# Start-up order of phase A (weight casts, first layer norms, transposes), the softmax tail of phase A attention, and the denominator round trip of phase B

A Trainium2 kernel in raw Bass for eight cores, reviewed for correctness before it was run.

## The reference

~~~python
import numpy as np
import jax
import jax.numpy as jnp
def _softmax(x, axis=-1):
    return jax.nn.softmax(x, axis=axis)
def _gelu(x):
    return jax.nn.gelu(x, approximate=True)
def _silu(x):
    return jax.nn.silu(x)
def _sigmoid(x):
    return jax.nn.sigmoid(x)
def _layernorm(x, axis=-1, eps=1e-5):
    m = jnp.mean(x, axis=axis, keepdims=True)
    v = jnp.var(x, axis=axis, keepdims=True)
    return (x - m) / jnp.sqrt(v + eps)
def _scatter_add(tgt, idx, src, axis=0):
    return tgt.at[idx].add(src)
def _segment_sum(src, seg, n):
    return jax.ops.segment_sum(src, seg, n)
kernel_name = 'mk_hybrid_d1_jaxref_1024_71bbf6'
def setup_inputs(seed: int = 0):
    np.random.seed(seed)
    _w = jnp.asarray
    def _L0_attn_a_setup():
        import jax, jax.numpy as jnp
        import numpy as np
        D_ATT_IN = 1024
        NUM_HEADS = 16
        D_Q = 64
        D_V = 64
        D_MODEL = 1024
        def _trunc_normal(key, shape, std):
            return jax.random.truncated_normal(key, -3.0, 3.0, shape, dtype=jnp.float32) * std
        key = jax.random.key(seed)
        k_x, k_q, k_k, k_v, k_o = jax.random.split(key, 5)
        def init_w(k, out_f, in_f):
            s = np.sqrt(2.0 / (in_f + out_f))
            return _trunc_normal(k, (out_f, in_f), s)
        return {'in_features': jax.random.normal(k_x, (4, 2048, D_ATT_IN), dtype=jnp.float32), 'w_q': init_w(k_q, NUM_HEADS * D_Q, D_ATT_IN), 'w_k': init_w(k_k, NUM_HEADS * D_Q, D_ATT_IN), 'w_v': init_w(k_v, NUM_HEADS * D_V, D_ATT_IN), 'w_o': init_w(k_o, D_MODEL, NUM_HEADS * D_V)}
    _L0_attn_a_in = _L0_attn_a_setup()
    def _L0_attn_b_setup():
        import jax, jax.numpy as jnp
        import numpy as np
        N_EMBD = 1024
        N_HEAD = 16
        HEAD_SIZE = 64
        LN_EPS = 0.001
        key = jax.random.key(seed)
        ks = jax.random.split(key, 7)
        B, S, D, H, E = (4, 2048, N_EMBD, N_HEAD, HEAD_SIZE)
        x = jax.random.normal(ks[0], (B, S, D), dtype=jnp.float32)
        scale = 1.0 / np.sqrt(D)
        Wq = jax.random.normal(ks[1], (H, D, E), dtype=jnp.float32) * scale
        Wk = jax.random.normal(ks[2], (H, D, E), dtype=jnp.float32) * scale
        Wv = jax.random.normal(ks[3], (H, D, E), dtype=jnp.float32) * scale
        Wo = jax.random.normal(ks[4], (H * E, D), dtype=jnp.float32) * scale
        gamma = jnp.ones((D,), dtype=jnp.float32)
        beta = jnp.zeros((D,), dtype=jnp.float32)
        return {'x': x, 'Wq': Wq, 'Wk': Wk, 'Wv': Wv, 'Wo': Wo, 'gamma': gamma, 'beta': beta}
    _L0_attn_b_in = _L0_attn_b_setup()
    def _L0_ffn_setup():
        import jax, jax.numpy as jnp
        import numpy as np
        D_MODEL = 1024
        M = 64
        INNER = 16
        key = jax.random.key(seed)
        ks = jax.random.split(key, 9)
        def init(k, shape, fan_in):
            bound = 1.0 / np.sqrt(fan_in)
            return jax.random.uniform(k, shape, jnp.float32, -bound, bound)
        x = jax.random.normal(ks[0], (16, 4096, D_MODEL), dtype=jnp.float32)
        Win = init(ks[1], (D_MODEL, M), D_MODEL)
        bin_ = init(ks[2], (M,), D_MODEL)
        W1 = init(ks[3], (M, INNER), 1)
        b1 = init(ks[4], (M, INNER), 1)
        W2 = init(ks[5], (M, INNER), INNER)
        b2 = init(ks[6], (M,), INNER)
        Wout = init(ks[7], (M, D_MODEL), M)
        bout = init(ks[8], (D_MODEL,), M)
        return {'x': x, 'Win': Win, 'bin_': bin_, 'W1': W1, 'b1': b1, 'W2': W2, 'b2': b2, 'Wout': Wout, 'bout': bout}
    _L0_ffn_in = _L0_ffn_setup()
    _d = {
        "L0_attn_a_in_features": _L0_attn_a_in["in_features"],
        "L0_attn_a_w_q": _L0_attn_a_in["w_q"],
        "L0_attn_a_w_k": _L0_attn_a_in["w_k"],
        "L0_attn_a_w_v": _L0_attn_a_in["w_v"],
        "L0_attn_a_w_o": _L0_attn_a_in["w_o"],
        "L0_attn_b_Wq": _L0_attn_b_in["Wq"],
        "L0_attn_b_Wk": _L0_attn_b_in["Wk"],
        "L0_attn_b_Wv": _L0_attn_b_in["Wv"],
        "L0_attn_b_Wo": _L0_attn_b_in["Wo"],
        "L0_attn_b_gamma": _L0_attn_b_in["gamma"],
        "L0_attn_b_beta": _L0_attn_b_in["beta"],
        "L0_ffn_Win": _L0_ffn_in["Win"],
        "L0_ffn_bin_": _L0_ffn_in["bin_"],
        "L0_ffn_W1": _L0_ffn_in["W1"],
        "L0_ffn_b1": _L0_ffn_in["b1"],
        "L0_ffn_W2": _L0_ffn_in["W2"],
        "L0_ffn_b2": _L0_ffn_in["b2"],
        "L0_ffn_Wout": _L0_ffn_in["Wout"],
        "L0_ffn_bout": _L0_ffn_in["bout"],
    }
    _x0 = _d["L0_attn_a_in_features"]
    _d["L0_attn_a_in_features"] = jax.random.normal(jax.random.fold_in(jax.random.key(seed), 1), (8, 4096, 1024), dtype=_x0.dtype)
    del _x0
    return _d
def reference(L0_attn_a_in_features, L0_attn_a_w_q, L0_attn_a_w_k, L0_attn_a_w_v, L0_attn_a_w_o, L0_attn_b_Wq, L0_attn_b_Wk, L0_attn_b_Wv, L0_attn_b_Wo, L0_attn_b_gamma, L0_attn_b_beta, L0_ffn_Win, L0_ffn_bin_, L0_ffn_W1, L0_ffn_b1, L0_ffn_W2, L0_ffn_b2, L0_ffn_Wout, L0_ffn_bout):
    def _L0_attn_a_ref(in_features, w_q, w_k, w_v, w_o):
        import jax, jax.numpy as jnp
        import numpy as np
        D_ATT_IN = 1024
        NUM_HEADS = 16
        D_Q = 64
        D_V = 64
        D_MODEL = 1024
        def _trunc_normal(key, shape, std):
            return jax.random.truncated_normal(key, -3.0, 3.0, shape, dtype=jnp.float32) * std
        q = jnp.einsum('oi,bsi->bso', w_q, in_features)
        k = jnp.einsum('oi,bsi->bso', w_k, in_features)
        v = jnp.einsum('oi,bsi->bso', w_v, in_features)
        s = in_features.shape[-2]
        scores = jnp.einsum('bqd,bkd->bqk', q, k) / jnp.sqrt(jnp.asarray(k.shape[-1], q.dtype))
        causal = jnp.tril(jnp.ones((s, s), dtype=bool))
        scores = jnp.where(causal[None, :, :], scores, -jnp.inf)
        att = jax.nn.softmax(scores, axis=-1)
        ctx = jnp.einsum('bqk,bkd->bqd', att, v)
        return jnp.einsum('oi,bsi->bso', w_o, ctx)
    def _L0_attn_b_ref(x, Wq, Wk, Wv, Wo, gamma, beta):
        import jax, jax.numpy as jnp
        import numpy as np
        N_EMBD = 1024
        N_HEAD = 16
        HEAD_SIZE = 64
        LN_EPS = 0.001
        B, S, D = x.shape
        H, _, E = Wq.shape
        q = jnp.einsum('bsd,hde->bhse', x, Wq)
        k = jnp.einsum('bsd,hde->bhse', x, Wk)
        v = jnp.einsum('bsd,hde->bhse', x, Wv)
        scores = jnp.einsum('bhse,bhte->bhst', q, k)
        causal = jnp.tril(jnp.ones((S, S), dtype=bool))
        scores = jnp.where(causal, scores / jnp.sqrt(jnp.float32(E)), jnp.float32(-jnp.inf))
        attn = jax.nn.softmax(scores, axis=-1)
        out = jnp.einsum('bhst,bhte->bhse', attn, v)
        heads = out.transpose(0, 2, 1, 3).reshape(B, S, H * E)
        y = x + heads @ Wo
        mu = jnp.mean(y, axis=-1, keepdims=True)
        var = jnp.mean(jnp.square(y - mu), axis=-1, keepdims=True)
        y = (y - mu) * jax.lax.rsqrt(var + LN_EPS) * gamma + beta
        return y
    def _L0_ffn_ref(x, Win, bin_, W1, b1, W2, b2, Wout, bout):
        import jax, jax.numpy as jnp
        import numpy as np
        D_MODEL = 1024
        M = 64
        INNER = 16
        s = jnp.einsum('btd,dm->btm', x, Win) + bin_
        h = jax.nn.relu(s[..., None] * W1 + b1)
        g = jnp.einsum('btmh,mh->btm', h, W2) + b2
        out = jnp.einsum('btm,md->btd', g, Wout) + bout
        return out
    x = L0_attn_a_in_features
    x = x + _L0_attn_a_ref(_layernorm(x, axis=-1), L0_attn_a_w_q, L0_attn_a_w_k, L0_attn_a_w_v, L0_attn_a_w_o)
    x = x + _L0_ffn_ref(_layernorm(x, axis=-1), L0_ffn_Win, L0_ffn_bin_, L0_ffn_W1, L0_ffn_b1, L0_ffn_W2, L0_ffn_b2, L0_ffn_Wout, L0_ffn_bout)
    x = x + _L0_attn_b_ref(_layernorm(x, axis=-1), L0_attn_b_Wq, L0_attn_b_Wk, L0_attn_b_Wv, L0_attn_b_Wo, L0_attn_b_gamma, L0_attn_b_beta)
    x = x + _L0_ffn_ref(_layernorm(x, axis=-1), L0_ffn_Win, L0_ffn_bin_, L0_ffn_W1, L0_ffn_b1, L0_ffn_W2, L0_ffn_b2, L0_ffn_Wout, L0_ffn_bout)
    return x
~~~

## The kernel before

This version passed the check below.

Parts that the change does not touch are left out, as marked.

~~~python
import numpy as np
import concourse.bass as bass
import concourse.mybir as mybir
from concourse.bass_utils import run_bass_kernel_spmd
from contextlib import ExitStack
F32 = mybir.dt.float32
BF16 = mybir.dt.bfloat16
AF = mybir.ActivationFunctionType
ALU = mybir.AluOpType
AXX = mybir.AxisListType.X
S, DM = 4096, 1024
NH = 16
NQA, QA = 16, 256
NQ2 = 8
LN_EPS = 1e-5
LNB_EPS = 1e-3
SHIFT = 60.0
ENGS = ("sync", "gpsimd", "tensor", "vector", "scalar")
ATTACH = ("gpsimd", "vector", "scalar")
class Sem:
    __slots__ = ("h", "n")
    def __init__(self, h):
        self.h = h
        self.n = 0
class Prog:
# ... lines 26 to 41 left out
    def finalize(self):
        awaited = {}
        for eng in ENGS:
            for ent in self.streams[eng]:
                if ent[0] == "wait":
                    _, sem, v = ent
                    awaited.setdefault(id(sem), set()).add(v)
        rank = {}
        for eng in ENGS:
# ... lines 51 to 57 left out
        for eng in ENGS:
            seen = {}
            held = None
            for ent in self.streams[eng]:
                if ent[0] == "op":
# ... lines 63 to 70 left out
                    if held is not None:
# ... lines 72 to 76 left out
                        held = None
                    def emit(e, b=build, a=att, k=k, h=sem.h if k else None):
                        ins = b(e)
                        if a is not None:
# ... lines 81 to 105 left out
def make_ctx(nc, p, EN, dsem, dr, alloc):
# ... lines 107 to 119 left out
    cx.order = 0
    def defer(delay, fn, token=None):
        cx.order += 1
        cx.put_off.append((cx.clock + delay, cx.order, fn, token))
# ... lines 124 to 137 left out
    cx.next_off = next_off
    def DL(delay, out, in_, sem, *after, eng="sync"):
        sem.n += 16
        tok = (sem, sem.n)
# ... lines 142 to 214 left out
    cx.new_rings = new_rings
    def bank():
        i = cx.f_n % len(cx.FB)
        cx.f_n += 1
# ... lines 219 to 273 left out
    def ffn(tiles, u, ready, engs, stored):
# ... lines 275 to 324 left out
        def stack():
# ... lines 326 to 338 left out
            yield 0.45
        def outp(t, oh):
            i, bk, free = bank()
            mm = E("tensor", lambda e_: e_.matmul(
# ... lines 343 to 368 left out
class Filler:
    def __init__(self, cx, main, chain=()):
        self.cx = cx
        self.main = list(main)
# ... lines 373 to 419 left out
def emit_phase_a(p, cx, alloc, psum):
    E, D, dsem, dr = cx.E, cx.D, cx.dsem, cx.dr
    bank, affine = cx.bank, cx.affine
    XT = alloc("XT", [128, 8, S], BF16)
    V = alloc("Va", [128, 32, DM], BF16)
    M = alloc("Ma", [128, 8, DM], BF16)
    G = alloc("Ga", [128, 8, DM], BF16)
# ... lines 427 to 437 left out
    SB = [psum("SA0"), psum("SA1")]
    AVB = [[psum(f"AV{t}{h}") for h in range(2)] for t in range(2)]
# ... lines 440 to 446 left out
    pair_free = [[], []]
    def load_pair(c, src):
        k = c % 2
        toks = pair_free[k]
# ... lines 451 to 466 left out
    def xt_tile(c, t):
        r0 = c * QA + t * 128
        return XT[:, :, r0:r0 + 128]
    def v_piece(c, t, oh):
        kt = 2 * c + t
        i, bk, free = bank()
# ... lines 473 to 481 left out
        cx.f_free[i] = ev
        v_ok[(kt, oh)] = ev
        yield 0.22
    def q_piece(c, jc):
        i, bk, free = bank()
        for ic in range(8):
            mm = E("tensor", lambda e_, ic=ic: e_.matmul(
                bk[:, 0:QA], M[:, ic, jc * 128:(jc + 1) * 128],
                XT[:, ic, c * QA:(c + 1) * QA],
                start=(ic == 0), stop=(ic == 7)), *(xt_ok[c] + [free] + m_ok))
            if ic % 2 and ic < 7:
                yield 0.22
        ev = E("scalar", lambda e_: e_.activation(
            qb[:, c % 2, jc, :], bk[:, 0:QA], AF.Copy, scale=1.0 / 32.0),
            mm, q_free[c % 2])
        cx.f_free[i] = ev
        q_ok[c] = ev
        yield 0.22
    def norm_sq(c, g):
        return E("vector", lambda e_: e_.tensor_tensor(
            sq, qb[:, c % 2, 4 * g:4 * g + 4, :],
            qb[:, c % 2, 4 * g:4 * g + 4, :], ALU.mult), q_ok[c], sq_free[0])
    def norm_mm(c, g, tok):
        i, bk, free = bank()
        for h in range(4):
            mm = E("tensor", lambda e_, h=h: e_.matmul(
                bk[:, 0:QA], ones128, sq[:, h, :], start=(h == 0), stop=(h == 3)),
                tok, free)
        sq_free[0] = mm
        k = 2 * (c % 2) + g
        a = E("vector", lambda e_: e_.reduce_max(
            nmx[:, k:k + 1], bk[:, 0:QA], axis=AXX), mm)
        cx.f_free[i] = a
        return a
    def norm_fin(c, a):
        k = c % 2
        s_ = E("vector", lambda e_: e_.tensor_tensor(
            cc[:, k:k + 1], nmx[:, 2 * k:2 * k + 1], nmx[:, 2 * k + 1:2 * k + 2],
            ALU.add), a)
        b = E("scalar", lambda e_: e_.activation(
            cc[:, k:k + 1], cc[:, k:k + 1], AF.Ln, bias=cx.epsn,
            scale=1024.0 * 1.02), s_, k_const)
        d = E("scalar", lambda e_: e_.activation(
            cc[:, k:k + 1], cc[:, k:k + 1], AF.Exp, scale=0.5), b)
        neg_ok[c] = E("vector", lambda e_: e_.tensor_scalar(
            negC[:, k:k + 1], cc[:, k:k + 1], -1.0, SHIFT, ALU.mult, ALU.add),
            d, negc_free[k])
    def v_pieces(c):
        return [(1.75, lambda t=t, oh=oh: v_piece(c, t, oh))
                for t in range(2) for oh in range(2)]
    def q_pieces(c):
        return [(0.9, lambda jc=jc: q_piece(c, jc)) for jc in range(8)]
    def norm_pieces(c):
# ... lines 535 to 544 left out
        return [(0.0, lambda: sq_(0)), (0.45, lambda: mm_(0)), (0.0, lambda: sq_(1)),
                (0.45, lambda: mm_(1)), (0.0, fin)]
    def main_pieces(c, with_q=True):
        v, n = v_pieces(c), norm_pieces(c)
        if not with_q:
            return n[0:1] + v[0:1] + n[1:3] + v[1:2] + n[3:] + v[2:]
        q = q_pieces(c)
        return (q[0:4] + n[0:1] + q[4:6] + n[1:2] + q[6:8] + n[2:3] + v[0:1] + n[3:]
                + v[1:])
    def t_pieces(c):
        k = c % 2
        st = {}
        def stats():
            st["a"] = cx.ln_stats(pair(c), 0, [x_in_ok[c]])
            yield 0.0
        def rstd():
# ... lines 561 to 571 left out
        def refill():
            pair_free[k] = [st[0][1], st[1][1]]
            if c >= 2:
                x_res_ok[c - 2] = load_pair(c - 2, dr["x"])
            yield 0.0
        return [(0.0, stats, 0.0), (0.0, rstd, 2.6), (0.0, lambda: aff(0), 1.0),
                (0.0, lambda: aff(1), 0.0), (0.85, lambda: tr(0), 1.4),
                (0.85, lambda: tr(1), 0.2), (0.0, refill, 0.0)]
    def f_pieces(c):
# ... lines 581 to 595 left out
            yield 0.0
        def lnb_out(t):
            i, tok = affine(pair(c)[t], 1, t, st["r"])
            r0 = c * QA + t * 128
            cx.lnt_free[i] = D("sync", dr["b_scr"][r0:r0 + 128, :], lnt[:, i, :],
                               bst[i], tok)
            st["a"] = tok
            yield 0.0
        def again():
            pair_free[k] = [st["o"], st["a"]]
            if c + 4 < NQA:
                x_in_ok[c + 4] = load_pair(c + 4, dr["x"])
            elif c + 2 < NQA:
                x_res_ok[c + 2] = load_pair(c + 2, dr["x"])
            yield 0.0
        return cx.ffn(pair(c), 1, lambda: [x1_ok[c]], ("vector", "scalar"), stored) + [
            (0.0, lnb, 0.3), (0.0, lnb_rstd, 2.8), (0.0, lambda: lnb_out(0), 1.0),
            (0.0, lambda: lnb_out(1), 0.3), (0.0, again, 0.5)]
    s_bank_free = [None, None]
    s_count = [0]
    exp_end, act_end = [0.0, 0.0], [0.0]
    av_free = [[None, None], [None, None]]
    att_free = [[] for _ in range(4)]
    asum_free = [None]
    def attention(c, fill, reserve):
        kcs = [2 * c, 2 * c + 1] + list(range(2 * c))
        n = len(kcs)
        base = s_count[0]
        s_count[0] += n
        par = c % 2
        at = {}
        total = fill.total
        q_last = [None]
        def s_step(i):
            kc = kcs[i]
            qo = 128 if kc == 2 * c + 1 else 0
            g = base + i
            bk = SB[g % 2]
            for jc in range(8):
                mm = E("tensor", lambda e_, jc=jc: e_.matmul(
                    bk[:, qo:QA], XT[:, jc, kc * 128:(kc + 1) * 128],
                    qb[:, par, jc, qo:QA], start=(jc == 0), stop=(jc == 7)),
                    q_ok[c], s_bank_free[g % 2], *xt_ok[c])
            q_last[0] = mm
            cx.tick(max(0.0, exp_end[g % 2] - cx.clock) + 0.88 * (QA - qo) / QA)
            act_end[0] = exp_end[g % 2] = max(act_end[0], cx.clock + 0.15) + 0.42
            sl = g % 4
            a = att[:, sl, :]
            ex = E("scalar", lambda e_: e_.activation(
                a[:, qo:QA], bk[:, qo:QA], AF.Exp, bias=negC[:, par:par + 1]),
                mm, neg_ok[c], *att_free[sl])
            s_bank_free[g % 2] = ex
            negc_free[par] = ex
            tok = ex
            if kc >= 2 * c:
                mo = 128 * (kc - 2 * c)
                tok = E("gpsimd", lambda e_: e_.affine_select(
                    out=a[:, mo:mo + 128], in_=a[:, mo:mo + 128],
                    compare_op=ALU.is_ge, fill=0.0, base=0,
                    pattern=[[1, 128]], channel_multiplier=-1), ex)
            at[i] = tok
        def av_step(i):
            kc = kcs[i]
            sl = (base + i) % 4
            tok = at[i]
            a = att[:, sl, :]
            qo = 128 if kc == 2 * c + 1 else 0
            if i == 0:
                ad = E("vector", lambda e_: e_.tensor_copy(asum, a), tok, asum_free[0])
            else:
                ad = E("vector", lambda e_: e_.tensor_tensor(
                    asum[:, qo:QA], asum[:, qo:QA], a[:, qo:QA], ALU.add),
                    tok, at["sum"])
            at["sum"] = ad
            for t in range(2):
                if kc == 2 * c + 1 and t == 0:
                    continue
                end = n - 1 if (c > 0 or t == 1) else 0
                for oh in range(2):
                    mm = E("tensor", lambda e_, t=t, oh=oh, end=end: e_.matmul(
                        AVB[t][oh], att[:, sl, t * 128:(t + 1) * 128],
                        V[:, kc, oh * 512:(oh + 1) * 512],
                        start=(i == 0), stop=(i == end)),
                        tok, av_free[t][oh] if i == 0 else None, v_ok[(kc, oh)])
            cx.tick(0.86 if kc != 2 * c + 1 else 0.43)
            att_free[sl] = [mm, ad]
            at["av"] = mm
        s_step(0)
        s_step(1)
        fill.run(reserve)
        for i in range(n):
            if i + 2 < n:
                s_step(i + 2)
            left = max(1, n - 1)
            fill.run(reserve + (total - reserve) * min(1.0, (i + 1) / left))
            av_step(i)
        fill.rest()
        q_free[par] = q_last[0]
        fi, fb, ffree = bank()
        for t in range(2):
            dm = E("tensor", lambda e_, t=t: e_.matmul(
                fb[:, t:t + 1], asum[:, t * 128:(t + 1) * 128],
                onesf, start=True, stop=True), at["sum"], ffree, k_const)
        asum_free[0] = dm
        d1 = E("vector", lambda e_: e_.tensor_scalar(
            den, fb[:, 0:2], 1e-37, None, ALU.max), dm)
        cx.f_free[fi] = d1
        d2 = E("vector", lambda e_: e_.reciprocal(rec, den), d1)
        for t in range(2):
            for oh in range(2):
                sl = slice(oh * 512, (oh + 1) * 512)
                ev = E("vector", lambda e_, t=t, oh=oh, sl=sl: e_.scalar_tensor_tensor(
                    xp[:, par, t, sl], AVB[t][oh], rec[:, t:t + 1],
                    xp[:, par, t, sl], ALU.mult, ALU.add),
                    at["av"], d2, x_res_ok[c])
                av_free[t][oh] = ev
        x1_ok[c] = ev
    for c in (0, 1):
        x_in_ok[c] = load_pair(c, dr["x"])
    wq_t = [XT[:, k, 2048:3072] for k in range(8)]
    wk_t = [XT[:, k, 3072:4096] for k in range(8)]
    wv_t = [XT[:, k, 1024:2048] for k in range(8)]
    wo_t = [V[:, 24 + k, :] for k in range(8)]
    wsem = [dsem(f"wst{i}") for i in range(12)]
    stg_free = [None] * 12
    order = []
    for k in range(8):
        order += [("wq_a", k, wq_t[k]), ("wk_a", k, wk_t[k])]
    for k in range(8):
        order += [("wv_a", k, wv_t[k]), ("wo_a", k, wo_t[k])]
    loads = {}
    def issue(i):
        nm, k, dst = order[i]
        s = i % 12
        loads[i] = D("sync", wstg(s), dr[nm][k * 128:(k + 1) * 128, :], wsem[s],
                     stg_free[s])
    def cast(i):
        nm, k, dst = order[i]
        s = i % 12
        if i % 2:
            tok = E("vector", lambda e_: e_.tensor_copy(dst, wstg(s)), loads[i])
        else:
            tok = E("scalar", lambda e_: e_.activation(dst, wstg(s), AF.Copy), loads[i])
        stg_free[s] = tok
        if i + 12 < 32:
            issue(i + 12)
        return tok
    fsem = dsem("fw")
    for i in range(12):
        issue(i)
    win_f = lnfT[:, 0:4, :].rearrange("p a b -> p (a b)").bitcast(F32)
    wl = D("scalar", win_f.rearrange("p (c x) -> p c x", c=8),
           dr["f_win"].rearrange("(c p) x -> p c x", p=128), fsem)
    wout_f = ff.rearrange("p a b -> p (a b)")
    D("scalar", wout_f[0:64, 0:DM], dr["f_wout"], fsem)
    wl = D("scalar", wout_f[64:65, 0:DM],
           dr["f_bout"].rearrange("(a b) -> a b", a=1), fsem)
    def emit(pieces):
        Filler(cx, [z[:2] for z in pieces]).rest()
    emit(t_pieces(0))
    emit(t_pieces(1))
    x_in_ok[2] = load_pair(2, dr["x"])
    x_in_ok[3] = load_pair(3, dr["x"])
    six = [SB[0], SB[1], AVB[0][0], AVB[0][1], AVB[1][0], AVB[1][1]]
    six_free = [None] * 6
    def ffn_constants():
        for h in range(2):
            cx.win_ok = E("vector", lambda e_, h=h: e_.tensor_copy(
                cx.win[:, :, h * 64:(h + 1) * 64],
                win_f.rearrange("p (c x) -> p c x", c=8)), wl)
        E("vector", lambda e_: e_.tensor_copy(cx.wout[0:64, :], wout_f[0:64, 0:DM]), wl)
        cx.wout_ok = E("vector", lambda e_: e_.tensor_copy(cx.wout[64:65, :], wout_f[64:65, 0:DM]), wl)
        gp = E("vector", lambda e_: e_.tensor_tensor(
            ff[:, 4, 0:8], cx.nb1p, cx.w2p, ALU.mult), cx.cst_in)
        gr = E("vector", lambda e_: e_.reduce_sum(cc[:, 0:1], ff[:, 4, 0:8], axis=AXX), gp)
        cx.nb1_ok = E("vector", lambda e_: e_.tensor_scalar(
            cx.nb1p, cx.nb1p, -1.0, None, ALU.mult), gp)
        i, bk, free = bank()
        gm = E("tensor", lambda e_: e_.matmul(
            bk[0:64, 0:1], cx.stack2, cc[:, 0:1], start=True, stop=True), gr, free, cx.k_stack)
        cx.gcon_ok = E("vector", lambda e_: e_.tensor_tensor(
            cx.gcon[0:64, :], bk[0:64, 0:1], cx.b2c[0:64, :], ALU.add), gm)
        cx.f_free[i] = cx.gcon_ok
    def product(lc, rc, lhs, rhs, dst, between, after):
        mm = {}
        for k in range(8):
            for u in range(6):
                mm[u] = E("tensor", lambda e_, k=k, u=u: e_.matmul(
                    six[u], lhs[k][:, (u // 2) * 128:(u // 2 + 1) * 128],
                    rhs[k][:, (u % 2) * 512:(u % 2 + 1) * 512],
                    start=(k == 0), stop=(k == 7)), lc[k], rc[k], six_free[u])
            between(k)
        done = []
        def evac(u):
            o = dst[:, u // 2, (u % 2) * 512:(u % 2 + 1) * 512]
            if u % 2:
                tok = E("vector", lambda e_: e_.tensor_copy(o, six[u % 6]), mm[u])
            else:
                tok = E("scalar", lambda e_: e_.activation(o, six[u % 6], AF.Copy), mm[u])
            six_free[u % 6] = tok
            done.append(tok)
        for u in range(6):
            evac(u)
        for u in range(6, 16):
            for k in range(8):
                mm[u] = E("tensor", lambda e_, k=k, u=u: e_.matmul(
                    six[u % 6], lhs[k][:, (u // 2) * 128:(u // 2 + 1) * 128],
                    rhs[k][:, (u % 2) * 512:(u % 2 + 1) * 512],
                    start=(k == 0), stop=(k == 7)), six_free[u % 6])
            evac(u)
            after(u)
        return [done[-2], done[-1]]
    tok = [cast(i_) for i_ in range(16)]
    turn = list(range(16, 32))
    def more_casts(u):
        for _ in range(2):
            if turn:
                tok.append(cast(turn.pop(0)))
    m_ok = product(tok[0:16:2], tok[1:16:2], wq_t, wk_t, M, lambda k: None, more_casts)
    emit(q_pieces(0))
    ffn_constants()
    first = norm_pieces(0)
    second = q_pieces(1)
    emit(first[0:1] + second[0:1] + first[1:3] + second[1:2] + first[3:])
    rest = second[2:]
    def between(k):
        if rest:
            emit([rest.pop(0)])
    g_ok = product(tok[16:32:2], tok[17:32:2], wv_t, wo_t, G, between, lambda u: None)
    for i_ in range(2):
        s_bank_free[i_] = six_free[i_]
    for u in range(2, 6):
        av_free[(u - 2) // 2][u % 2] = six_free[u]
    emit(v_pieces(0))
    wb_sem = dsem("wb")
    wb_rows = [(nm, k) for nm in ("wk_b", "wq_b", "wv_b", "wo_b") for k in range(8)]
    for c in range(NQA):
        main, aux = [], []
        if c + 1 < NQA:
            main = main_pieces(c + 1, with_q=(c > 0))
        T = t_pieces(c + 2) if c + 2 < NQA else []
        F = f_pieces(c - 1) if c > 0 else []
        if F and T:
            chain = (F[0:9] + T[0:1] + F[9:11] + T[1:2] + F[11:12] + T[2:4] + F[12:14]
                     + T[4:5] + F[14:16] + T[5:] + F[16:])
        else:
            chain = F or T
        attention(c, Filler(cx, main, chain), 4.2 if main else 0.0)
        for _ in range(4 if c else 0):
            if wb_rows:
                nm, k = wb_rows.pop(0)
                p.op("gpsimd", lambda e_, nm=nm, k=k: e_.dma_start(
                    out=dr[nm + "_s"][k * 128:(k + 1) * 128, :],
                    in_=dr[nm][k * 128:(k + 1) * 128, :]), wb_sem, 16)
    emit(f_pieces(NQA - 1))
def emit_phase_b(p, cx, alloc, psum, psum2):
    E, D, dsem, dr = cx.E, cx.D, cx.dsem, cx.dr
    bank, DL = cx.bank, cx.DL
    VB = alloc("VB", [128, 32, 16, 65], BF16)
    wr = alloc("wrB", [128, 3, 8, 512], BF16)
    kr = alloc("krB", [128, 2, S], BF16)
    qr = alloc("qrB", [128, 2, 512], BF16)
    BT = alloc("BT", [128, 8, 512], BF16)
    U = alloc("U", [65, 2, 2, 512], F32)
    RB = alloc("RB", [64, 2, 512], F32)
    DN = alloc("DN", [128, 2, 8], F32)
    att = alloc("attB", [128, 3, 2, 512], BF16)
    CTX = alloc("CTX", [128, 2, 8, 512], BF16)
    xt = alloc("xtB", [128, 4, DM], F32)
    yt = alloc("ytB", [128, 2, DM], F32)
    lnt = alloc("lntB", [128, 2, DM], BF16)
    gamB = alloc("gamB", [128, DM], F32)
    betB = alloc("betB", [128, DM], F32)
    kst = alloc("kst", [128, 3, 512], BF16)
    sq = alloc("sqB", [128, 4, 512], BF16)
    sel32 = alloc("sel32", [128, 32], BF16)
    sel8 = alloc("sel8", [128, 8], F32)
    csel = alloc("csel", [128, 16], BF16)
    sm_ = cx.small
    nq, nk, nkn, nk2 = sm_[:, 0:2], sm_[:, 2:4], sm_[:, 4:6], sm_[:, 6:8]
    cv = sm_[:, 8:10]
    neg_t = alloc("negCB", [128, 2, 8], F32)
    negC = [neg_t[:, 0, :], neg_t[:, 1, :]]
    cmx = sm_[:, 10:18]
    ones128 = cx.ones128
    SS = [psum2("SB0"), psum2("SB1")]
    AV = psum2("AVB")
    cx.new_rings([psum("FB0"), psum("FB1")], lnt, 2)
    gsem = dsem("gb")
    D("sync", gamB, dr["gam"].rearrange("(a b) -> a b", a=1).to_broadcast([128, DM]), gsem)
# ... lines 886 to 890 left out
    z2 = E("vector", lambda e_: e_.memset(sel8, 0.0))
    k_sel8 = E("gpsimd", lambda e_: e_.affine_select(
        out=sel8, in_=sel8, compare_op=ALU.not_equal, fill=1.0,
        base=0, pattern=[[-16, 8]], channel_multiplier=1), z2)
    k_ones = E("vector", lambda e_: e_.memset(VB[:, :, :, 64:65], 1.0))
# ... lines 896 to 907 left out
    def w_load():
# ... lines 909 to 913 left out
        s = n % 3
        w_at[seq[n]] = (wr[:, s, :, :], DL(
            0.5, wr[:, s, :, :],
            dr[nm + "_s"].rearrange("(c p) o -> p c o", p=128)[:, :, half * 512:(half + 1) * 512],
            wsem[s], w_free[s]), s)
    def w_done(key, tok):
        assert key == seq[w_next[0] - 3] if w_next[0] < len(seq) else True
        w_free[w_at[key][2]] = tok
        w_load()
# ... lines 923 to 939 left out
    def ev_eng(n):
        return "scalar" if n <= 3 else "vector"
    def copy_out(eng, out, in_, scale, *after):
        if eng == "scalar":
            return E("scalar", lambda e_: e_.activation(out, in_, AF.Copy, scale=scale), *after)
        return E("vector", lambda e_: e_.tensor_scalar(out, in_, scale, None, ALU.mult), *after)
    def bt_pieces(n):
        st = {}
        def load(t):
            i, free = cx.lnt_slot()
            r0 = n * 512 + t * 128
            st[t] = (i, DL(0.5, lnt[:, i, :], dr["b_scr"][r0:r0 + 128, :], bsem[i], free))
            yield 0.0
        def tr(t):
# ... lines 954 to 960 left out
    def kq_piece(kind, n, pr):
        nm, scr, scale = (("wk_b", "k_scr", 1.0), ("wq_b", "q_scr", 0.125))[kind == "q"]
        key = (nm, pr // 4, n - 1)
        w, w_ok, _ = w_at[key]
        i, bk, free = bank()
        for c in range(8):
            mm = E("tensor", lambda e_, c=c: e_.matmul(
                bk, w[:, c, (pr % 4) * 128:(pr % 4 + 1) * 128], BT[:, c, :],
                start=(c == 0), stop=(c == 7)), *(bt_ok[n] + [free, w_ok]))
# ... lines 970 to 974 left out
        kst_n[0] += 1
        ev = copy_out(("vector", ev_eng(n))[pr % 2], kst[:, s, :], bk, scale,
                      mm, *kst_free[s])
        cx.f_free[i] = ev
        o = DL(2.5, dr[scr][pr, :, n * 512:(n + 1) * 512], kst[:, s, :], kssem[s], ev)
        (k_ok if kind == "k" else q_ok)[n, pr] = o
        z = sq_n[0] % 4
        sq_n[0] += 1
        sqt = E("vector", lambda e_: e_.tensor_tensor(
            sq[:, z, :], kst[:, s, :], kst[:, s, :], ALU.mult), ev, sq_free[z])
        kst_free[s] = [o, sqt]
        sq_of[kind, pr] = (z, sqt)
        yield 0.25
    def norm_piece(kind, n, g):
        i, bk, free = bank()
        for j in range(4):
            z, sqt = sq_of[kind, 4 * g + j]
            mm = E("tensor", lambda e_, j=j, z=z: e_.matmul(
                bk[32 * j:32 * j + 32, :], sel32, sq[:, z, :], start=True, stop=True,
                tile_position=(0, 32 * j)), sqt, free, k_sel32)
            sq_free[z] = mm
        dst = (nkn if kind == "k" else nq)[:, g:g + 1]
        a = E("vector", lambda e_: e_.reduce_max(dst, bk, axis=AXX), mm)
        cx.f_free[i] = a
        st_free[kind, g] = a
        yield 0.4
# ... lines 1001 to 1079 left out
    def prev_pieces(m):
        st = {}
        CX = CTX[:, m % 2, :, :]
        def load():
# ... lines 1084 to 1087 left out
            yield 0.0
        def op(t, oh):
            if (m, 7) not in ctx_ok:
                cx.release(1e9)
# ... lines 1092 to 1129 left out
        def norm(t):
            y = yt[:, t % 2, :]
            a = E("vector", lambda e_: e_.scalar_tensor_tensor(
                y, y, cx.mv[:, 0, t % 2, 0:1], gamB, ALU.subtract, ALU.mult),
                st["r", t // 2], gb_ok)
            b = E("vector", lambda e_: e_.scalar_tensor_tensor(
                xt[:, t, :], y, cx.rst[:, 0, 0, t % 2:t % 2 + 1], xt[:, t, :],
                ALU.mult, ALU.add), a, st["xb", t])
            y_free[t % 2] = b
            st["x3", t] = b
            yield 0.0
        def stored(g, tok):
            for t in (2 * g, 2 * g + 1):
                r0 = m * 512 + t * 128
                o = DL(2.0, dr["out"][r0:r0 + 128, :], xt[:, t, :], osem[g], tok)
            for t in (2 * g, 2 * g + 1):
                x_free[t] = [o]
        ops = [[(2.0, lambda t=t, oh=oh: op(t, oh)) for t in (2 * g, 2 * g + 1)
                for oh in range(2)] for g in range(2)]
        ops[0][0] = ops[0][0] + (lambda: (m, 7) in ctx_ok,)
        ops[1][0] = ops[1][0] + (lambda: ("x3", 1) in st,)
        chain = []
        for g in range(2):
            t = 2 * g
            chain += [(0.0, lambda t=t: stats(t), 0.7, lambda t=t: ("y", t, 1) in st),
                      (0.0, lambda t=t: stats(t + 1), 0.7, lambda t=t: ("y", t + 1, 1) in st),
                      (0.0, lambda g=g: rstd(g), 2.4),
# ... lines 1157 to 1159 left out
        for g in range(2):
# ... lines 1161 to 1164 left out
            f[0] = f[0][:2] + (2.5,)
            chain += f
        return [(0.0, load)], ops, chain, seen[1]
    krsem = [dsem("kr0"), dsem("kr1")]
    qrsem = [dsem("qr0"), dsem("qr1")]
# ... lines 1170 to 1172 left out
    att_free = [None] * 3
    av_free = [None]
    u_free = [[], []]
    rb_free = [None]
    dsm = [dsem("dn0"), dsem("dn1")]
    rsm = [dsem("rw0"), dsem("rw1")]
    rbs = dsem("rb")
    pairs = [(i, pr) for i in range(NQ2) for pr in range(8)]
    def kq_load(x):
# ... lines 1182 to 1196 left out
    for x, (i, pr) in enumerate(pairs):
        kcs = [4 * i + j for j in range(4)] + list(range(4 * i))
        for n, kc in enumerate(kcs):
            steps.append((x, i, pr, kc, n, len(kcs)))
    at = {}
    def span(i, kc, n, cnt):
        j = kc - 4 * i
        return 128 * j if 0 <= j and n < cnt - 1 else 0
    def s_step(g):
# ... lines 1206 to 1210 left out
        for h in range(2):
            mm = E("tensor", lambda e_, h=h: e_.matmul(
                bk[:, h, qo:512], kr[64 * h:64 * h + 64, s, kc * 128:(kc + 1) * 128],
                qr[64 * h:64 * h + 64, s, qo:512], start=True, stop=True,
                tile_position=(64 * h, 0)), a, b, s_free[g % 2])
        if n == cnt - 1:
            kq_free[s] = mm
        sl = g % 3
        ex = E("scalar", lambda e_: e_.activation(
            att[:, sl, :, qo:512], bk[:, :, qo:512], AF.Exp,
            bias=negC[i % 2][:, pr:pr + 1]), mm, neg_ok[i], att_free[sl])
        w_ = (512 - qo) / 512.0
        cx.tick(max(0.0, exp_end[g % 2] - cx.clock) + 0.42 * w_)
        act_end[0] = exp_end[g % 2] = max(act_end[0], cx.clock + 0.15) + 0.19 + 0.853 * w_
        s_free[g % 2] = ex
        neg_free[i % 2] = ex
        tok = ex
        j = kc - 4 * i
        if j >= 0:
            hi = 128 * j + 128
            tok = E("gpsimd", lambda e_: e_.affine_select(
                out=att[:, sl, :, qo:hi], in_=att[:, sl, :, qo:hi],
                compare_op=ALU.is_ge, fill=0.0, base=qo - 128 * j,
                pattern=[[0, 2], [1, hi - qo]], channel_multiplier=-1), ex)
        at[g] = tok
    def av_step(g):
        x, i, pr, kc, n, cnt = steps[g]
        qo = span(i, kc, n, cnt)
        sl = g % 3
        for h in range(2):
            mm = E("tensor", lambda e_, h=h: e_.matmul(
                AV[0:65, h, qo:512], VB[:, kc, 2 * pr + h, :], att[:, sl, h, qo:512],
                start=(n == 0), stop=(n == cnt - 1)),
                at[g], av_free[0] if n == 0 else None, v_ok[kc, pr // 4], k_ones)
        cx.tick(max(0.0, exp_end[g % 2] - cx.clock) + 0.43 * (512 - qo) / 512.0)
        att_free[sl] = mm
        return mm
    def scaled(x):
        while x >= 0 and pairs[x] not in ctx_ok:
            cx.next_off()
    def finish(x, mm):
        scaled(x - 2)
        i, pr = pairs[x]
        s = x % 2
        u = U[:, s, :, :]
        ev = E("vector", lambda e_: e_.tensor_copy(u, AV[0:65, :, :]), mm, *u_free[s])
        av_free[0] = ev
        dn = DL(2.4, DN[:, s, :], u[64:65, :, :].rearrange("p a b -> p (a b)"), dsm[s], ev,
                eng="scalar")
        st = {}
        def recip():
            scaled(x - 1)
            a = E("vector", lambda e_: e_.tensor_scalar(
                DN[:, s, :], DN[:, s, :], 1e-37, None, ALU.max), dn)
            b = E("vector", lambda e_: e_.reciprocal(DN[:, s, :], DN[:, s, :]), a)
            st["r"] = DL(0.8, dr["r_scr"][s].rearrange("(p c) -> p c", c=8), DN[:, s, :],
                         rsm[s], b, eng="scalar")
            st["b"] = DL(3.4, RB.rearrange("p a b -> p (a b)"),
                         dr["r_scr"][s].rearrange("(a b) -> a b", a=1).to_broadcast([64, 1024]),
                         rbs, st["r"], rb_free[0], eng="scalar")
        def scale():
            for h in range(2):
                o = CTX[64 * h:64 * h + 64, i % 2, pr, :]
                tok = E("vector", lambda e_, h=h, o=o: e_.tensor_tensor(
                    o, u[0:64, h, :], RB[:, h, :], ALU.mult), st["b"], ctx_free[i % 2])
            rb_free[0] = tok
            u_free[s] = [tok, dn]
            ctx_ok[i, pr] = tok
        cx.defer(5.6, recip)
        cx.defer(12.5, scale)
    def width(g):
        x, i, pr, kc, n, cnt = steps[g]
        return 512 - span(i, kc, n, cnt)
    kq, v = next_pieces(0)
    ld, tr = bt_pieces(0)
    start = ld[0:2] + tr[0:1] + ld[2:3] + tr[1:2] + ld[3:4] + tr[2:4]
    Filler(cx, start + kq + with_next_bt(v, 1)).rest()
    kq_load(0)
    kq_load(1)
    s_step(0)
    s_step(1)
    for i in range(NQ2):
        main, chain = [], []
        if i >= 1:
            ld, ops, chain, f_tr = prev_pieces(i - 1)
        if i + 1 < NQ2:
            if i >= 1:
                kq, v = next_pieces(i + 1, ops)
                main = ld + kq + with_next_bt(v, i + 2, f_tr)
            else:
                kq, v = next_pieces(i + 1)
                main = kq + with_next_bt(v, i + 2)
        else:
            main = ld + ops[0] + ops[1]
        fill = Filler(cx, main, chain)
        mine = [gg for gg in range(len(steps)) if steps[gg][1] == i]
        act = sum(0.19 + 2 * width(gg) * 0.000833 for gg in mine)
        acc = 0.0
        for gg in mine:
            x, _, pr, kc, n, cnt = steps[gg]
            if n == 0 and x > 0 and x + 1 < len(pairs):
                while pairs[x + 1] not in q_ok:
                    fill.run(fill.done + 0.2, True)
                kq_load(x + 1)
            if gg + 2 < len(steps):
                while steps[gg + 2][1] not in neg_ok:
                    fill.run(fill.done + 0.2, True)
                s_step(gg + 2)
            acc += 0.19 + 2 * width(gg) * 0.000833
            fill.run(fill.total * acc / act + (1.3 if n == 0 else 0.0))
            mm = av_step(gg)
            if n == cnt - 1:
                finish(x, mm)
        fill.rest()
    ld, ops, chain, _ = prev_pieces(NQ2 - 1)
    Filler(cx, ld + ops[0] + ops[1], chain).rest()
    cx.release(1e9)
def build_nc():
    nc = bass.Bass("TRN2", target_bir_lowering=False)
    def din(name, shape):
        return nc.dram_tensor(name, shape, F32, kind="ExternalInput").ap()
    def scratch(name, shape, dt):
        return nc.dram_tensor(name, shape, dt, kind="Internal").ap()
# ... lines 1334 to 1340 left out
    dr["out"] = nc.dram_tensor("out", [S, DM], F32, kind="ExternalOutput").ap()
# ... lines 1342 to 1344 left out
    dr["k_scr"] = scratch("k_scr", [8, 128, S], BF16)
    dr["r_scr"] = scratch("r_scr", [2, 1024], F32)
    for n in ("wq_b", "wk_b", "wv_b", "wo_b"):
        dr[n + "_s"] = scratch(n + "_s", [DM, DM], BF16)
# ... lines 1349 to 1357 left out
    EN = {eng: Sem(top.enter_context(nc.semaphore("s_" + eng))) for eng in ENGS}
    dsems = []
    def dsem(name):
        s_ = Sem(top.enter_context(nc.semaphore("d_" + name)))
        dsems.append(s_)
        return s_
    def allocators(stack):
        def alloc(name, shape, dt):
            return stack.enter_context(nc.sbuf_tensor(name, shape, dt)).ap()
        def psum(name):
            return stack.enter_context(nc.psum_tensor(name, [128, 512], F32)).ap()
        def psum2(name):
            return stack.enter_context(nc.psum_tensor(name, [128, 2, 512], F32)).ap()
# ... lines 1371 to 1386 left out
    with nc.Block() as block:
        @block.sync
        def _(eng):
            for fn in p.streams["sync"]:
                fn(eng)
        @block.gpsimd
        def _(eng):
            for fn in p.streams["gpsimd"]:
                fn(eng)
        @block.tensor
        def _(eng):
            for fn in p.streams["tensor"]:
                fn(eng)
        @block.vector
# ... lines 1401 to 1409 left out
_CACHE = {}
def kernel(L0_attn_a_in_features, L0_attn_a_w_q, L0_attn_a_w_k, L0_attn_a_w_v,
# ... lines 1412 to 1415 left out
    B = x.shape[0]
# ... lines 1417 to 1432 left out
~~~

## The change

The change fills idle time on the tensor engine. In phase A the first two row pairs are loaded between the weight rows, their layer norms run between the weight casts, and their transposes run inside the first weight product. The closing normalisation of each attention chunk becomes a closure that is emitted after the first two score steps of the next chunk, so the tensor engine need not wait for it. In phase B the softmax denominators are laid out as 32 rows of 32, and their three DMAs move from the scalar queue to the gpsimd queue with longer planned delays.

~~~diff
--- before.py
+++ after.py
@@ -616,9 +616,9 @@
     exp_end, act_end = [0.0, 0.0], [0.0]
     av_free = [[None, None], [None, None]]
     att_free = [[] for _ in range(4)]
     asum_free = [None]
-    def attention(c, fill, reserve):
+    def attention(c, fill, reserve, prev_end):
         kcs = [2 * c, 2 * c + 1] + list(range(2 * c))
         n = len(kcs)
         base = s_count[0]
         s_count[0] += n
@@ -681,8 +681,10 @@
             att_free[sl] = [mm, ad]
             at["av"] = mm
         s_step(0)
         s_step(1)
+        if prev_end:
+            prev_end()
         fill.run(reserve)
         for i in range(n):
             if i + 2 < n:
                 s_step(i + 2)
@@ -690,29 +692,29 @@
             fill.run(reserve + (total - reserve) * min(1.0, (i + 1) / left))
             av_step(i)
         fill.rest()
         q_free[par] = q_last[0]
-        fi, fb, ffree = bank()
-        for t in range(2):
-            dm = E("tensor", lambda e_, t=t: e_.matmul(
-                fb[:, t:t + 1], asum[:, t * 128:(t + 1) * 128],
-                onesf, start=True, stop=True), at["sum"], ffree, k_const)
-        asum_free[0] = dm
-        d1 = E("vector", lambda e_: e_.tensor_scalar(
-            den, fb[:, 0:2], 1e-37, None, ALU.max), dm)
-        cx.f_free[fi] = d1
-        d2 = E("vector", lambda e_: e_.reciprocal(rec, den), d1)
-        for t in range(2):
-            for oh in range(2):
-                sl = slice(oh * 512, (oh + 1) * 512)
-                ev = E("vector", lambda e_, t=t, oh=oh, sl=sl: e_.scalar_tensor_tensor(
-                    xp[:, par, t, sl], AVB[t][oh], rec[:, t:t + 1],
-                    xp[:, par, t, sl], ALU.mult, ALU.add),
-                    at["av"], d2, x_res_ok[c])
-                av_free[t][oh] = ev
-        x1_ok[c] = ev
-    for c in (0, 1):
-        x_in_ok[c] = load_pair(c, dr["x"])
+        def end():
+            fi, fb, ffree = bank()
+            for t in range(2):
+                dm = E("tensor", lambda e_, t=t: e_.matmul(
+                    fb[:, t:t + 1], asum[:, t * 128:(t + 1) * 128],
+                    onesf, start=True, stop=True), at["sum"], ffree, k_const)
+            asum_free[0] = dm
+            d1 = E("vector", lambda e_: e_.tensor_scalar(
+                den, fb[:, 0:2], 1e-37, None, ALU.max), dm)
+            cx.f_free[fi] = d1
+            d2 = E("vector", lambda e_: e_.reciprocal(rec, den), d1)
+            for t in range(2):
+                for oh in range(2):
+                    sl = slice(oh * 512, (oh + 1) * 512)
+                    ev = E("vector", lambda e_, t=t, oh=oh, sl=sl: e_.scalar_tensor_tensor(
+                        xp[:, par, t, sl], AVB[t][oh], rec[:, t:t + 1],
+                        xp[:, par, t, sl], ALU.mult, ALU.add),
+                        at["av"], d2, x_res_ok[c])
+                    av_free[t][oh] = ev
+            x1_ok[c] = ev
+        return end
     wq_t = [XT[:, k, 2048:3072] for k in range(8)]
     wk_t = [XT[:, k, 3072:4096] for k in range(8)]
     wv_t = [XT[:, k, 1024:2048] for k in range(8)]
     wo_t = [V[:, 24 + k, :] for k in range(8)]
@@ -742,8 +744,10 @@
         return tok
     fsem = dsem("fw")
     for i in range(12):
         issue(i)
+        if i % 6 == 5:
+            x_in_ok[i // 6] = load_pair(i // 6, dr["x"])
     win_f = lnfT[:, 0:4, :].rearrange("p a b -> p (a b)").bitcast(F32)
     wl = D("scalar", win_f.rearrange("p (c x) -> p c x", c=8),
            dr["f_win"].rearrange("(c p) x -> p c x", p=128), fsem)
     wout_f = ff.rearrange("p a b -> p (a b)")
@@ -751,12 +755,8 @@
     wl = D("scalar", wout_f[64:65, 0:DM],
            dr["f_bout"].rearrange("(a b) -> a b", a=1), fsem)
     def emit(pieces):
         Filler(cx, [z[:2] for z in pieces]).rest()
-    emit(t_pieces(0))
-    emit(t_pieces(1))
-    x_in_ok[2] = load_pair(2, dr["x"])
-    x_in_ok[3] = load_pair(3, dr["x"])
     six = [SB[0], SB[1], AVB[0][0], AVB[0][1], AVB[1][0], AVB[1][1]]
     six_free = [None] * 6
     def ffn_constants():
         for h in range(2):
@@ -804,15 +804,24 @@
                     start=(k == 0), stop=(k == 7)), six_free[u % 6])
             evac(u)
             after(u)
         return [done[-2], done[-1]]
-    tok = [cast(i_) for i_ in range(16)]
+    tp = [t_pieces(0), t_pieces(1)]
+    tok = [cast(i_) for i_ in range(6)]
+    emit(tp[0][:4])
+    tok += [cast(i_) for i_ in range(6, 12)]
+    emit(tp[1][:4])
+    tok += [cast(i_) for i_ in range(12, 16)]
+    def transposes(k):
+        if k in (3, 6):
+            emit(tp[k // 6][4:])
+            x_in_ok[2 + k // 6] = load_pair(2 + k // 6, dr["x"])
     turn = list(range(16, 32))
     def more_casts(u):
         for _ in range(2):
             if turn:
                 tok.append(cast(turn.pop(0)))
-    m_ok = product(tok[0:16:2], tok[1:16:2], wq_t, wk_t, M, lambda k: None, more_casts)
+    m_ok = product(tok[0:16:2], tok[1:16:2], wq_t, wk_t, M, transposes, more_casts)
     emit(q_pieces(0))
     ffn_constants()
     first = norm_pieces(0)
     second = q_pieces(1)
@@ -828,10 +837,11 @@
         av_free[(u - 2) // 2][u % 2] = six_free[u]
     emit(v_pieces(0))
     wb_sem = dsem("wb")
     wb_rows = [(nm, k) for nm in ("wk_b", "wq_b", "wv_b", "wo_b") for k in range(8)]
+    end = None
     for c in range(NQA):
-        main, aux = [], []
+        main = []
         if c + 1 < NQA:
             main = main_pieces(c + 1, with_q=(c > 0))
         T = t_pieces(c + 2) if c + 2 < NQA else []
         F = f_pieces(c - 1) if c > 0 else []
@@ -839,15 +849,16 @@
             chain = (F[0:9] + T[0:1] + F[9:11] + T[1:2] + F[11:12] + T[2:4] + F[12:14]
                      + T[4:5] + F[14:16] + T[5:] + F[16:])
         else:
             chain = F or T
-        attention(c, Filler(cx, main, chain), 4.2 if main else 0.0)
+        end = attention(c, Filler(cx, main, chain), 4.6 if main else 0.0, end)
         for _ in range(4 if c else 0):
             if wb_rows:
                 nm, k = wb_rows.pop(0)
                 p.op("gpsimd", lambda e_, nm=nm, k=k: e_.dma_start(
                     out=dr[nm + "_s"][k * 128:(k + 1) * 128, :],
                     in_=dr[nm][k * 128:(k + 1) * 128, :]), wb_sem, 16)
+    end()
     emit(f_pieces(NQA - 1))
 def emit_phase_b(p, cx, alloc, psum, psum2):
     E, D, dsem, dr = cx.E, cx.D, cx.dsem, cx.dr
     bank, DL = cx.bank, cx.DL
@@ -857,9 +868,9 @@
     qr = alloc("qrB", [128, 2, 512], BF16)
     BT = alloc("BT", [128, 8, 512], BF16)
     U = alloc("U", [65, 2, 2, 512], F32)
     RB = alloc("RB", [64, 2, 512], F32)
-    DN = alloc("DN", [128, 2, 8], F32)
+    DN = alloc("DN", [32, 2, 32], F32)
     att = alloc("attB", [128, 3, 2, 512], BF16)
     CTX = alloc("CTX", [128, 2, 8, 512], BF16)
     xt = alloc("xtB", [128, 4, DM], F32)
     yt = alloc("ytB", [128, 2, DM], F32)
@@ -1255,30 +1266,30 @@
         u = U[:, s, :, :]
         ev = E("vector", lambda e_: e_.tensor_copy(u, AV[0:65, :, :]), mm, *u_free[s])
         av_free[0] = ev
         dn = DL(2.4, DN[:, s, :], u[64:65, :, :].rearrange("p a b -> p (a b)"), dsm[s], ev,
-                eng="scalar")
+                eng="gpsimd")
         st = {}
         def recip():
             scaled(x - 1)
             a = E("vector", lambda e_: e_.tensor_scalar(
                 DN[:, s, :], DN[:, s, :], 1e-37, None, ALU.max), dn)
             b = E("vector", lambda e_: e_.reciprocal(DN[:, s, :], DN[:, s, :]), a)
-            st["r"] = DL(0.8, dr["r_scr"][s].rearrange("(p c) -> p c", c=8), DN[:, s, :],
-                         rsm[s], b, eng="scalar")
+            st["r"] = DL(0.8, dr["r_scr"][s].rearrange("(p c) -> p c", c=32), DN[:, s, :],
+                         rsm[s], b, eng="gpsimd")
             st["b"] = DL(3.4, RB.rearrange("p a b -> p (a b)"),
                          dr["r_scr"][s].rearrange("(a b) -> a b", a=1).to_broadcast([64, 1024]),
-                         rbs, st["r"], rb_free[0], eng="scalar")
+                         rbs, st["r"], rb_free[0], eng="gpsimd")
         def scale():
             for h in range(2):
                 o = CTX[64 * h:64 * h + 64, i % 2, pr, :]
                 tok = E("vector", lambda e_, h=h, o=o: e_.tensor_tensor(
                     o, u[0:64, h, :], RB[:, h, :], ALU.mult), st["b"], ctx_free[i % 2])
             rb_free[0] = tok
             u_free[s] = [tok, dn]
             ctx_ok[i, pr] = tok
-        cx.defer(5.6, recip)
-        cx.defer(12.5, scale)
+        cx.defer(8.0, recip)
+        cx.defer(16.5, scale)
     def width(g):
         x, i, pr, kc, n, cnt = steps[g]
         return 512 - span(i, kc, n, cnt)
     kq, v = next_pieces(0)
~~~

## The check

The check is the build for the chip, then a run in the instruction-level simulator with its race detector on. The run must end, and the outputs must be finite and agree with the reference within bounds. The ways it can end:

A. it passes
B. a data race: two accesses to the same memory (SBUF, PSUM or DRAM) that nothing orders, a PSUM bank conflict among them
C. a semaphore race: a wait that different increments can meet, or an increment or clear that is not ordered with a wait and can change what the wait sees
D. deadlock or hang: instructions wait on each other for ever, whether the build finds the cycle, the simulator stops, or the run times out
E. NaN or inf turns up in an output or on the way
F. wrong values: finite, but they differ from the reference by more than the check allows
G. a read of memory that was never written or still holds another tile's data, or an access out of bounds
H. the build refuses the kernel: no space, an operand or instruction that the hardware rules do not allow, or a check of the builder such as low-precision accumulation
I. the chip stops the program with an error

## The review, before the run

**Layer-norm staging ring at start-up (highest risk).** `t_pieces` returns `stats, rstd, aff(0), aff(1), tr(0), tr(1), refill`. Each `aff` takes a slot of `lnt` through `affine`, which returns `(slot, token)`. The slot is free again only once the matching `tr` has been emitted and has set its free token.

The old order was `emit(t_pieces(0))`, then `emit(t_pieces(1))`, so at most two slots were live. The new order is `emit(tp[0][:4])`, casts, `emit(tp[1][:4])`, casts. Both `tp[i][4:]` come later, inside `product`. Four slots are therefore live before the first transpose is emitted.

The phase A ring size is not shown, so it is bounded by space, in bytes per partition:
- XT 65536, V 65536, M and G 32768, `xp` 16384, `qb` 8192, `att` 2048, `sq` 2048, `asum` 1024. Total 193536.
- The Trainium skill's SBUF page gives about 208 KiB usable, which is 212992. That leaves 19456.
- `lnfT` [128,8,256] bf16 takes 4096, `ff` at least 5 x 256 fp32 = 5120, `win` 2048, `wout` 2048. That leaves about 6100 before identity, ones and constants.
- A slot costs 2048, so two fit, three at the very most, and four do not.

Phase B says 2 outright: `cx.new_rings([...], lnt, 2)`. The loop's chain order `T[4:5] + F[14:16] + T[5:]` also suits a two-slot ring.

With two slots, `aff(0)` of chunk 1 gets slot 0 again. Its free token is still the initial one, because `tr(0)` of chunk 0 has not been emitted. With three slots, `aff(1)` of chunk 1 wraps the same way.

Accidental ordering was looked for:
- `tr(0)` of chunk 0 sits on the tensor queue after the k=3 matmuls. Those need casts up to `tok[7]`, and `tr` itself needs its own `aff` token. Both precede chunk 1's `aff`, so nothing puts the read after the overwrite.
- Chunk 1's `aff` waits on its load and statistics. The casts before it wait only on loads. Nothing there waits for the tensor engine, so nothing puts the overwrite after the read.

The tensor read and the second `aff` write of one slot are unordered. If the write wins, XT rows of chunk 0 hold chunk 1's data.

The `mv`/`rst` scratch for `u=0` is doubtful for the same reason. The transpose work that used to stand between two `t_pieces` is gone.

**Deferred attention end.** Safe.
- `prev_end()` runs before any `fill.run` and before `av_step(0)`, so `asum_free`, `av_free` and `x1_ok` are set before use.
- `at`, `par` and `c` are closure variables of the right call.
- `f_pieces` reads `x1_ok` through a lambda.
- `bank()` is called when no filler piece is half done.
- `x_res_ok[c]` is set by the refill or `again` of attention c at the latest.
- The last chunk is covered by `end()` before `emit(f_pieces(NQA - 1))`.

**Weight staging.** 12 slots of 4 KiB match V[:, 0:24]. `stg_free` guards the second round. Transposes of chunks 0 and 1 write XT columns 0 to 511, clear of `wv_t`, `wq_t` and `wk_t`.

**PSUM in the product.** The transposes use the `bank()` ring, and the open groups are in `six`. No start flag reaches another group's bank.

**Pair loads.** `load_pair(2)` follows the refill of chunk 0 and `load_pair(3)` that of chunk 1. Safe.

**Phase B denominators.**
- 32 x 32 equals 1024 on both sides of each DMA into or out of DN.
- DN grows by 192 bytes and should fit.
- `r_scr`, DN, U and RB are ordered through `dn`, `b`, `st["r"]`, `st["b"]`, `u_free` and `rb_free`, as before.
- Each of `dsm`, `rsm` and `rbs` moves wholly to gpsimd, and 16 per DMA still matches the waits.
- The planned times 2.4, 8.0 and 16.5 keep the emission order. A gpsimd DMA waits only for work already emitted, so no cycle shows.

**Numerics.** Unchanged.

**Least trust:** `emit(tp[1][:4])` ahead of `emit(tp[0][4:])`.

A 0.16, B 0.70, C 0.02, D 0.03, E 0.01, F 0.04, G 0.02, H 0.02, I 0.00.

Forecast: B.

## The result

The version failed with a data race.

~~~text
RaceCondition: Single-core race (core 0)
WRITE(lntA) without proper synchronization with prior op READ(lntA) which is PE instruction #25, but this WRITE is only synchronized with PE instructions through #0.
Prior Instruction I-1967 :  PE Matmult out=[dt.bfloat16@FA0_set:[[1024, 128], [1, 128]]] in=[dt.bfloat16@ident_set:[[128, 128], [1, 128]], dt.bfloat16@lntA_set:[[2048, 128], [1, 128]]] start_tensor_calc=True stop_tensor_calc=True is_transpose=True tile_size=(128, 128) tile_position=(0, 0) 
Current Instruction I-18289 : DVE TensorScalarPtr wait:S[s_scalar]>=10 out=[dt.bfloat16@lntA_set:[[2048, 128], [1, 1024]]] in=[dt.float32@xp_set+2048:[[4096, 128], [1, 1024]], dt.float32@mv_set:[[8, 128], [1, 1]], dt.float32@rst_set:[[8, 128], [1, 1]]] op0=AluOpType.subtract reverse0=False op1=AluOpType.mult reverse1=False apply_transpose=False is_tensor_scalar_addr=False is_scalar_tensor_tensor=False is_tensor_tensor_scan=False negate_second_output=False  update:S[s_vector]++1
~~~

## The repair

A later version passed the same check. Against the failing version:

~~~diff
--- before.py
+++ after.py
@@ -802,27 +802,29 @@
                     six[u % 6], lhs[k][:, (u // 2) * 128:(u // 2 + 1) * 128],
                     rhs[k][:, (u % 2) * 512:(u % 2 + 1) * 512],
                     start=(k == 0), stop=(k == 7)), six_free[u % 6])
             evac(u)
             after(u)
         return [done[-2], done[-1]]
     tp = [t_pieces(0), t_pieces(1)]
     tok = [cast(i_) for i_ in range(6)]
     emit(tp[0][:4])
-    tok += [cast(i_) for i_ in range(6, 12)]
-    emit(tp[1][:4])
-    tok += [cast(i_) for i_ in range(12, 16)]
+    tok += [cast(i_) for i_ in range(6, 16)]
     def transposes(k):
-        if k in (3, 6):
-            emit(tp[k // 6][4:])
-            x_in_ok[2 + k // 6] = load_pair(2 + k // 6, dr["x"])
+        if k == 3:
+            emit(tp[0][4:])
+            emit(tp[1][:4])
+            x_in_ok[2] = load_pair(2, dr["x"])
     turn = list(range(16, 32))
     def more_casts(u):
+        if u == 7:
+            emit(tp[1][4:])
+            x_in_ok[3] = load_pair(3, dr["x"])
         for _ in range(2):
             if turn:
                 tok.append(cast(turn.pop(0)))
     m_ok = product(tok[0:16:2], tok[1:16:2], wq_t, wk_t, M, transposes, more_casts)
     emit(q_pieces(0))
     ffn_constants()
     first = norm_pieces(0)
     second = q_pieces(1)
     emit(first[0:1] + second[0:1] + first[1:3] + second[1:2] + first[3:])
~~~

## Why

**The fault.** Phase A's layer-norm staging buffer has two slots. The tool prints a row of 2048 bf16 elements for `lntA`, and each staged row has 1024. Each `aff` piece fills one slot and the matching `tr` piece reads it. `t_pieces` lists `stats, rstd, aff(0), aff(1), tr(0), tr(1), refill`, so `[:4]` ends after both `aff` pieces and `[4:]` holds the reads.

The failing version emits, in this order:

1. `emit(tp[0][:4])`: chunk 0 fills slots 0 and 1.
2. `emit(tp[1][:4])`: chunk 1 fills slots 0 and 1 again.
3. Inside `product`, at `k in (3, 6)`: `emit(tp[k // 6][4:])`. Only now are the reads of chunk 0 emitted.

In phase A a token exists only after its instruction has been emitted. At step 2 no transpose has been emitted, so the write into slot 0 has no tensor token to wait on.

**The message.** The reader is a PE `is_transpose=True` on `lntA` at offset 0 into `FA0`. Before it, `product` emits 6 matmuls for each of k = 0, 1, 2, 3, which is 24. Instruction #25 fits the first transpose of chunk 0's `tr(0)`.

The writer reads `xp_set+2048`. A row of `xp` has 4096 elements, indexed pair, tile and 1024 columns, so 2048 is pair 1, tile 0. This is chunk 1's `aff(0)`. Its only wait is `S[s_scalar]>=10`, and "through #0" says that no PE instruction is ordered before it. Chunk 1's `aff(1)` stands in the same relation to slot 1, but the check stopped at the first pair.

**The repair.** The lines that remove the fault are the removal of `emit(tp[1][:4])` from between the casts, and `emit(tp[0][4:])` followed by `emit(tp[1][:4])` under `if k == 3:`. Chunk 0's transposes are now emitted first, so chunk 1's `aff` can take their tokens as the condition for reusing the slots. The lines of `affine` and `tr` that pass the token are left out of the listing, but the passing check shows that the order holds. This is a cure: the write now waits for the read.

The other lines follow from the move or serve the schedule:

- `tok += [cast(i_) for i_ in range(6, 16)]` joins two cast groups that no longer have anything between them. It orders nothing about `lntA`.
- `load_pair(2)` stays behind chunk 0's `refill`. `load_pair(3)` stays behind chunk 1's.
- Moving `emit(tp[1][4:])` from k = 6 to `if u == 7:` is not called for by the race. Keeping it at k = 6 with chunk 1's `[:4]` at k = 3 should also be ordered; not run.

The repair leaves the deferred `end` and the phase B denominator path as they were, and that version passed. Neither was at fault under this check.

**Not settled.** The failing run stopped at its first race, so no wrong value was seen. The tool lists the read as the prior operation, so this block was probably read before the overwrite in that run. What the later column blocks would have read is unknown. On the review's doubt over `mv` and `rst`, the run reached chunk 1's `aff(0)`, which reads both after that chunk's `stats` and `rstd` have written them, and the tool's report names only `lntA`. That speaks against the doubt, but the lines that write them are left out of the listing.

## On a chip

Yes, it could do harm: chunk 1's normalised rows could overwrite slot 0 while chunk 0's transposes still read it, and `XT` would then hold wrong tokens. This rests on the code and on the Trainium skill's page "Trainium Architecture — The Big Picture", which says that engines run in parallel and are ordered only by semaphores. Which side would win on a chip was not run.

## The review in hindsight

The review forecast B and named the place that failed: `emit(tp[1][:4])` ahead of `emit(tp[0][4:])`.

The deciding step was to split the piece list at index 4 and count live slots, four against a ring of two. It then asked what token the second `aff` could wait on: "Its free token is still the initial one, because `tr(0)` of chunk 0 has not been emitted." The tool's "through #0" says the same. The search for accidental ordering in both directions, through the casts, closed the remaining way out.

Small flaws remain. "XT rows of chunk 0" should be columns, since `xt_tile` is `XT[:, :, r0:r0 + 128]`. The space budget was a long way to a bound that allowed two or three slots; it sufficed only because both counts fail. The `mv`/`rst` doubt was raised without naming a writer and a reader, and the tool's report names no race on those tiles.

## What to carry to other kernels

When a change splits a piece list so that producers of several items are emitted before the consumers of the first, count the live items against the slots of every ring they pass through. In a kernel that takes tokens at emission, a slot's reuse can wait only on a reader already emitted, so an overrun of the ring becomes a missing wait instead of a stall. Then check whether anything else (another wait, an explicit drain or a barrier) orders the read and the overwrite in either direction; if nothing does, it is a race, and if something puts the overwrite first, the read gets the wrong item.
